# A change to a kernel

A Trainium2 kernel in raw Bass. Each change is traced through the code before it is run; then its result is given, and at the end why.

## The inputs

From the reference program:

~~~python
kernel_name = 'mk_recurrent_d2_jaxref_r8_e3ce61'
~~~

The reference program's inputs, by name, type and shape:

~~~text
L0_attn_x: float32 [16, 256, 128]
L0_attn_phazor: float32 [128, 2]
L0_attn_phazor_init: float32 [128, 2]
L0_attn_last_conv_re: float32 [128]
L0_attn_last_conv_im: float32 [128]
L0_ffn_router_w: float32 [128, 32]
L0_ffn_w_gate: float32 [32, 128, 96]
L0_ffn_w_up: float32 [32, 128, 96]
L0_ffn_w_down: float32 [32, 96, 128]
L0_ffn_sh_gate: float32 [128, 256]
L0_ffn_sh_up: float32 [128, 256]
L0_ffn_sh_down: float32 [256, 128]
L0_ffn_sh_gate_w: float32 [128, 1]
L1_attn_wq: float32 [128, 128]
L1_attn_bq: float32 [128]
L1_attn_wk: float32 [128, 128]
L1_attn_bk: float32 [128]
L1_attn_wv: float32 [128, 128]
L1_attn_bv: float32 [128]
L1_ffn_w_gate: float32 [8, 128]
L1_ffn_w_fc: float32 [8, 64, 128]
L1_ffn_w_proj: float32 [8, 128, 64]
~~~

## The kernel

This version passes the check below. Parts that the changes do not touch are left out, as marked.

~~~python
from contextlib import ExitStack
import concourse.bass as bass
from concourse import mybir
ALU = mybir.AluOpType
ACT = mybir.ActivationFunctionType
AX = mybir.AxisListType
F32 = mybir.dt.float32
BF16 = mybir.dt.bfloat16
I32 = mybir.dt.int32
U32 = mybir.dt.uint32
P = 128
SEQ = 256
NSEQ = 16
NT = NSEQ * SEQ // P
GT = 4
NG = NT // GT
GW = GT * P
E0, I0, TOP0 = 32, 96, 4
ISH = 256
E1, I1 = 8, 64
CH1 = E1 * I1 // P
NH = 2
HT = NT // NH
ST = -(-(HT * P * TOP0 + E0 * (P - 1)) // P // GT) * GT
SG = ST // GT
FSEQ = NSEQ // 2
VW = P + 1
NORM_AT = {0: 3, 4: 4, 6: 5, 8: 6, 10: 7}
BATCHES = ((0, 2), (2, 2), (4, 1), (5, 1), (6, 1), (7, 1))
BT = 8
EARLY = 2
EPS = 1e-5
FIRST = 2
SCALE = float(P) ** -0.5
class Chain:
    def __init__(self, eng, sem):
        self.eng, self.sem, self.n, self.base = eng, sem, 0, 0
    def mark(self, ins):
        self.n += 1
        ins.then_inc(self.sem, 1)
        return self.base + self.n
    def after(self, mark):
        self.eng.wait_ge(self.sem, mark)
    def link(self, ins):
        self.after(self.mark(ins))
    def link_beside(self, step, count):
        done = [0]
        def link(ins):
            m = self.mark(ins)
            if done[0] < count:
                step(done[0])
                done[0] += 1
            self.after(m)
        return link
def turned(b):
    return NORM_AT.get(b)
def summed(b):
    for ahead in (2, 1):
        if b >= 0 and turned(b + ahead) is not None:
            return 2 * turned(b + ahead) + 2 - ahead
    return None
def gated(b):
    if b == -1:
        return 0
    for k, (first, count) in enumerate(BATCHES[1:], 1):
        if turned(b - 2) == first + count - 1:
            return k
    return None
def batch_of(b):
    for k, (first, count) in enumerate(BATCHES):
        if first <= b // 2 < first + count:
            return k, b - 2 * first
def rsqrt_steps(nc, link, y, v, h):
    w = y.shape[-1]
    yi, vi, half, t = y.bitcast(I32), v.bitcast(I32), h[:, 0:w], h[:, w:2 * w]
    link(nc.vector.tensor_scalar(yi, vi, 1, None, ALU.logical_shift_right))
    nc.vector.tensor_scalar(half, v, -0.5, None, ALU.mult)
    link(nc.vector.tensor_scalar(yi, yi, -1.0, float(0x5F3759DF), ALU.mult, ALU.add))
    for _ in range(3):
        link(nc.vector.tensor_tensor(t, y, y, ALU.mult))
        link(nc.vector.tensor_tensor(t, t, half, ALU.mult))
        link(nc.vector.scalar_tensor_tensor(out=y, in0=t, scalar=1.5, in1=y, op0=ALU.add, op1=ALU.mult))
def build(nc, x, phazor, phazor_init, last_re, last_im, router_w, w_gate, w_up, w_down, sh_gate, sh_up,
          sh_down, sh_gate_w, wq, bq, wk, bk, wv, bv, w_gate1, w_fc, w_proj, out):
    slot_rows = [nc.dram_tensor(f"slot_rows{r}", [ST * P, P], F32, kind="Internal").ap() for r in range(NH)]
    expert_rows = [nc.dram_tensor(f"expert_rows{r}", [ST * P, P], F32, kind="Internal").ap() for r in range(NH)]
    slot_groups = [t.rearrange("(g p j) d -> g p (j d)", p=P, j=GT) for t in slot_rows]
    expert_groups = [t.rearrange("(g p j) d -> g p (j d)", p=P, j=GT) for t in expert_rows]
    x_rows = x.rearrange("b (t p) d -> p (b t) d", p=P)
    out_rows = out.rearrange("b (t p) d -> b p t d", p=P)
    ctx = ExitStack()
    with ctx:
        def sb(name, shape, dt=F32):
            return ctx.enter_context(nc.sbuf_tensor(name, shape, dt))
        def sem(name):
            return ctx.enter_context(nc.semaphore(name))
        x_tok = sb("x_tok", [P, NT, P])
        xn_tok = sb("xn_tok", [P, NT, P])
        xnT = sb("xnT", [P, NT * P])
        sh_tok = sb("sh_tok", [P, NT, P])
        w_gu = sb("w_gu", [P, E0, 2 * I0])
        w_dn = sb("w_dn", [I0, E0 * P])
        logits = sb("logits", [P, NT, E0 + 1])
        top_w = sb("top_w", [P, NT * TOP0])
        slot_of = sb("slot_of", [P, NT * TOP0], I32)
        tile_expert = sb("tile_expert", [1, NH * ST], I32)
        ident = sb("ident", [P, P])
        ones = sb("ones", [P, P])
        rw = sb("rw", [P, E0 + 1])
        shg = sb("shg", [P, ISH])
        shu = sb("shu", [P, ISH])
        shd = sb("shd", [P, ISH // P, P])
        sh_gate_t = sb("sh_gate_t", [P, NT])
        raw1 = sb("raw1", [P, 3, P])
        raw_fc = sb("raw_fc", [P, CH1, P])
        raw_pr = sb("raw_pr", [P, E1, I1])
        raw_g1 = sb("raw_g1", [E1, P])
        w1T = sb("w1T", [P, 2 * P + 2])
# ... lines 119 to 210 left out
        ON_POOL = NSEQ - 2
        ps = ctx.enter_context(nc.psum_tensor("ps", [P, 8, 512], F32))
        def bank(n, width=512):
            return ps[:, n, 0:width]
# ... lines 215 to 275 left out
        c_xn_kept = sem("c_xn_kept")
        c_lg = sem("c_lg")
        c_lgs = sem("c_lgs")
        d_qk = sem("d_qk")
        d_v = sem("d_v")
        d_h = sem("d_h")
        d_qks = sem("d_qks")
        d_vs = sem("d_vs")
# ... lines 284 to 307 left out
        N_W = 12
        N_FILL = 6
        RANKS_AFTER, IDS_AFTER = 2, 6
        N = NH * SG
        def half_starts(n):
            return n % SG == 0
        def half_ends(n):
            return n % SG == SG - 1
        def turned_s(n):
            b = EARLY - 1 + n // 2
            return b if n and n % 2 == 0 and b < NSEQ else None
        def norm_step(n):
            since = n - (NH * SG + 1 - 5 * FSEQ // 2)
            return (since // 5, since % 5) if since >= 0 else (0, -1)
        def down_bank(n):
            return 0 if n == N - 1 else 6
        block = ctx.enter_context(nc.Block())
        @block.sync
        def _(sp):
            sp.dma_start(phz[:, 0:2], phazor).then_inc(phazor_in, 16)
            def load_x(r):
                for g in range(r * NG // NH, (r + 1) * NG // NH):
                    sp.dma_start(x_tok[:, g * GT:(g + 1) * GT, :],
                                 x_rows[:, g * GT:(g + 1) * GT, :]).then_inc(x_in[g], 16)
            def fill(r):
                flat = slot_rows[r].rearrange("(p c a n) d -> p c a (n d)", p=P, c=N_FILL, n=GT)
                for c in range(N_FILL):
                    sp.dma_start(flat[:, c, :, :], zeros[:, 0:GW].rearrange("p (a n) -> p a n", a=1)
                                 .to_broadcast([P, ST // GT // N_FILL, GW])).then_inc(filled[r], 16)
# ... lines 337 to 368 left out
            def load(r, it, slot):
                if not (isinstance(it, int) and it < 4 and r == 0):
                    sp.wait_ge(e_xT, r * SG + it - 4 + 1)
                sp.dma_start(rows[slot], slot_groups[r][bass.ds(it, 1), :, :]
                             .rearrange("a p n -> (a p) n")).then_inc(rows_in[slot], 16)
# ... lines 374 to 380 left out
            def store_out(b):
                if b < ON_POOL:
                    sp.wait_ge(p_fin, b + 1)
                else:
                    sp.wait_ge(d_fin, b - ON_POOL + 1)
                sp.dma_start(out_rows[b:b + 1, :, :, :].rearrange("a p t d -> (a p) t d"),
                             fin[:, 2 * b:2 * b + 2, :]).then_inc(stored, 16)
# ... lines 388 to 413 left out
            def scaled(dst, table, by):
                return g.tensor_scalar(dst, table, by, None, ALU.mult)
            def cmul(re, im, ar, ai, br, bi, t0, t1):
                scaled(re, ar, br)
                scaled(im, ai, br)
                scaled(t0, ai, bi)
                chain.link(scaled(t1, ar, bi))
                g.tensor_tensor(re, re, t0, ALU.subtract)
                return g.tensor_tensor(im, im, t1, ALU.add)
# ... lines 423 to 477 left out
        def _(pe):
            pe.wait_ge(pool_c, 1)
            pe.wait_ge(zero_set, 1)
            def warm(times):
                for _ in range(times):
                    pe.matmul(bank(5), ident[:], zeros[:, 0:GW], start=True, stop=True)
            def logits_of(it):
                pe.wait_ge(xT_sb, it + 1)
                if it == 0:
                    pe.wait_ge(rw_in, 32)
                if it >= 2:
                    pe.wait_ge(lg_sb, it - 1)
                for j in range(GT):
                    mm = pe.matmul(ps[:, 2 + it % 2, j * (E0 + 1):(j + 1) * (E0 + 1)],
                                   xnT[:, (it * GT + j) * P:(it * GT + j + 1) * P], rw[:], start=True, stop=True)
                mm.then_inc(lg_ps, 1)
            def ranks(r):
                pe.wait_ge(pool_c, 7)
                w = GT * E0
                for g in range(HT // GT):
                    if r == 0 and g:
                        warm(1)
                    pe.wait_ge(picked_ready, r * HT // GT + g + 1)
# ... lines 501 to 507 left out
            def tile_ids(r):
                pe.wait_ge(ex_ready, r + 1)
                pe.transpose(ps[0:1, 7, 0:ST], tile_ex[0:ST, :], ident[0:ST, 0:ST]).then_inc(exT_row, 1)
            def turn_half(r):
                for it in range(r * NG // NH, (r + 1) * NG // NH):
                    pe.wait_ge(xn_ready, it + 1)
                    if it >= 2:
                        pe.wait_ge(xT_sb, it - 1)
                    for j in range(GT):
                        mm = pe.transpose(ps[:, it % 2, j * P:(j + 1) * P], xn_tok[:, it * GT + j, :], ident[:])
                    mm.then_inc(xT_ps, 1)
                    if it % (NG // NH):
                        logits_of(it - 1)
                logits_of((r + 1) * NG // NH - 1)
# ... lines 522 to 545 left out
            def shared_in(it, u, first=False):
                if not first:
                    pe.wait_ge(sh_hid, it - 1)
                xg = xnT[:, bass.ds(it * SEQ, SEQ)]
                for c in range(2):
                    pe.matmul(ps[:, 2 * u, c * SEQ:(c + 1) * SEQ], shg[:, c * P:(c + 1) * P], xg,
                              start=True, stop=True)
                for c in range(2):
                    mm = pe.matmul(ps[:, 2 * u + 1, c * SEQ:(c + 1) * SEQ], shu[:, c * P:(c + 1) * P], xg,
                                   start=True, stop=True)
                mm.then_inc(sh_ps, 1)
            def shared_out(it, u):
                pe.wait_ge(sh_hid, it + 1)
                if not (isinstance(it, int) and it < 2):
                    pe.wait_ge(sh_done, it - 1)
                for j in range(2):
                    for c in range(2):
                        mm = pe.matmul(ps[:, 4 + u, j * P:(j + 1) * P], hs_h[u][:, c, j * P:(j + 1) * P],
                                       shd[:, c, :], start=(c == 0), stop=(c == 1))
                mm.then_inc(sh_dn, 1)
            def turn_s(b):
                pe.wait_ge(recurred, b + 1)
                if not (isinstance(b, int) and b == 0):
                    pe.wait_ge(s_tok, b)
                for j in range(2):
                    mm = pe.transpose(ps[:, 7, j * P:(j + 1) * P], s_rec[:, j * P:(j + 1) * P], ident[:])
                mm.then_inc(s_ps, 1)
            HS = NSEQ // NH
# ... lines 574 to 598 left out
            def ids(at):
                _, v = nc.values_load_multi_w_load_instructions(
                    tile_expert[0:1, bass.ds(at, GT)], engines=[mybir.EngineType.PE], min_val=0, max_val=E0 - 1,
                    skip_runtime_bounds_check_because="VectorE clamps the ids to E0 - 1")
                return v
            def rows_T(n, slot, fills, first=False):
                pe.wait_ge(rows_in[slot], fills * 16)
                if not first:
                    pe.wait_ge(e_xTs, n)
                for j in range(GT):
                    mm = pe.transpose(ps[:, 0, j * P:(j + 1) * P], rows[slot][:, j * P:(j + 1) * P], ident[:])
                mm.then_inc(e_xT, 1)
            def act_T(n, u, first=False):
                pe.wait_ge(e_act, n + 1)
                if not first:
                    pe.wait_ge(e_aTs, n)
                for j in range(GT):
                    mm = pe.transpose(ps[0:I0, 5, j * P:(j + 1) * P], act[u][:, j, :], ident[:])
                mm.then_inc(e_aT, 1)
            def down(n, u, e, first=False):
                pe.wait_ge(e_aTs, n + 1)
                if not first and n < N - 1:
                    pe.wait_ge(e_out, n)
                for j in range(GT):
                    mm = pe.matmul(ps[:, down_bank(n), j * P:(j + 1) * P], actT[u][:, j * P:(j + 1) * P],
                                   w_dn[:, bass.ds(e[j] * P, P)], start=True, stop=True)
                mm.then_inc(e_dn, 1)
            def gate_up(n, u, e, first=False):
                pe.wait_ge(e_xTs, n + 1)
                if not first:
                    pe.wait_ge(e_act, n - 1)
                for j in range(GT):
                    mm = pe.matmul(ps[:, 1 + 2 * u + j // 2, (j % 2) * 256:(j % 2) * 256 + 2 * I0],
                                   exT[u][:, j * P:(j + 1) * P],
                                   w_gu[:, bass.ds(e[j], 1), :].rearrange("p a n -> p (a n)"),
                                   start=True, stop=True)
                mm.then_inc(e_gu, 1)
            def turn_xn(p):
                pe.wait_ge(c_xn, p + 1)
                for j in range(4):
                    mm = pe.transpose(ps[:, 7, j * P:(j + 1) * P], xn1[:, j, :], ident[:])
                mm.then_inc(c_xnT, 1)
            def gate_logits(p):
                pe.wait_ge(c_xn_kept, p + 1)
                for j in range(4):
                    mm = pe.matmul(ps[:, 7, 2 * SEQ - (4 - j) * E1:2 * SEQ - (3 - j) * E1],
                                   xn_tok[:, p * 4 + j, :], g1T[:], start=True, stop=True)
                return mm
            def turn_between(p):
                if p:
                    pe.wait_ge(c_lgs, p)
                turn_xn(p)
            def logits_between(p):
                gate_logits(p).then_inc(c_lg, 1)
            def first_products():
                logits_between(FSEQ // 2 - 2)
                pe.wait_ge(biases, 2)
                pe.wait_ge(e_act, N - 1)
                project(0)
                pe.wait_ge(c_lgs, FSEQ // 2 - 1)
                values(0)
            def start_half(n):
                rows_T(n, n % 4, n // 4 + 1, n == 0)
                rows_T(n + 1, (n + 1) % 4, (n + 1) // 4 + 1)
                gate_up(n, n % 2, ids(n * GT), n == 0)
            def stage_e(n, turn=None):
                e_down = None if half_starts(n) else ids((n - 1) * GT)
                e_next = None if half_ends(n) else ids((n + 1) * GT)
                if e_next is not None:
                    gate_up(n + 1, (n + 1) % 2, e_next, n == 0)
                if e_next is not None and not half_ends(n + 1):
                    rows_T(n + 2, (n + 2) % 4, (n + 2) // 4 + 1)
                act_T(n, n % 2, n == 0)
                if turn is not None:
                    turn()
                if e_down is not None:
                    down(n - 1, (n - 1) % 2, e_down, n == 1)
                if half_ends(n):
                    down(n, n % 2, ids(n * GT))
            def turned_rows(b):
                return xn_tok[:, b * 2:b * 2 + 2, :]
            def project(b):
                pe.wait_ge(c_xn_kept, b // 2 + 1)
                if b:
                    pe.wait_ge(d_nmx, b)
                pe.matmul(ps[:, 6 if b else 1, 0:SEQ], w1T[:, 0:P], turned_rows(b), start=True, stop=True).then_inc(d_qk, 1)
            def values(b):
                if b:
                    pe.wait_ge(d_vs, b)
                for j in range(2):
                    pe.matmul(ps[:, 7, j * VW:(j + 1) * VW], ones_bf[:], bv_rows[:], start=True, stop=False)
                    mm = pe.matmul(ps[:, 7, j * VW:(j + 1) * VW], turned_rows(b)[:, j, :], w1T[:, P:P + VW],
                                   start=False, stop=True)
                mm.then_inc(d_v, 1)
            for n in range(N):
                q, step = norm_step(n)
                turn = None
                if turned_s(n) is not None:
                    turn = lambda: turn_s(turned_s(n))
                if q and step == 2:
                    turn = lambda: turn_between(q - 1)
                if q and step == 3:
                    turn = lambda: logits_between(q - 1)
                if n == N - 1:
                    turn = first_products
                if half_starts(n):
                    start_half(n)
                stage_e(n, turn)
            def expert_sum(b, u, first):
                pe.wait_ge(d_hs, b + 1)
                if not first:
                    pe.wait_ge(d_moe_read, b)
                for j in range(2):
                    for c in range(CH1):
                        mm = pe.matmul(ps[:, 3, j * P:(j + 1) * P], hg[u][:, c, j * P:(j + 1) * P], prT[:, c, :],
                                       start=(c == 0), stop=(c == CH1 - 1))
                mm.then_inc(d_moe, 1)
            def turn_gates(k):
                pe.wait_ge(d_gate, k + 1)
                for j in range(4 * BATCHES[k][1]):
                    mm = pe.matmul(ps[:, j // 4, (j % 4) * P:(j % 4 + 1) * P],
                                   gate_parts[:, j, :, :].rearrange("p a e -> p (a e)"), ident_bf[:],
                                   start=True, stop=True)
                mm.then_inc(d_gT, 1)
            pe.wait_ge(sel_in, 32)
            pe.wait_ge(biases, 2)
            def scores(b):
                pe.wait_ge(d_qks, b + 1)
                for j in range(2):
                    mm = pe.matmul(ps[:, 6, j * SEQ:(j + 1) * SEQ], key_of[:, j * P:(j + 1) * P], turned_rows(b),
                                   start=True, stop=True)
                mm.then_inc(d_s, 1)
            def hidden_of(b):
                if b:
                    pe.wait_ge(d_hg, b)
                for c in range(CH1):
                    mm = pe.matmul(ps[:, 4 + c // 2, (c % 2) * SEQ:(c % 2 + 1) * SEQ], fcT[:, c, :], turned_rows(b),
                                   start=True, stop=True)
                mm.then_inc(d_h, 1)
            def turn_shares(b):
                pe.wait_ge(d_p, b + 1)
                if b:
                    pe.wait_ge(d_os, b)
                for k in range(2):
                    for j in range(2):
                        mm = pe.transpose(ps[:, 2, k * SEQ + j * P:k * SEQ + (j + 1) * P],
                                          pr[:, j, k * P:(k + 1) * P], ident[:])
                mm.then_inc(d_pT, 1)
            def spread_gates(b, batch, place):
                pe.wait_ge(d_gTs, batch + 1)
                for c in range(CH1):
                    mm = pe.matmul(ps[:, c // 2, (c % 2) * SEQ:(c % 2 + 1) * SEQ], expert_sel[:, c, :],
                                   gT[batch % 2][:, place * SEQ:(place + 1) * SEQ], start=True, stop=True)
                mm.then_inc(d_gb, 1)
            def output(b, u):
                pe.wait_ge(d_pTs, b + 1)
                for j in range(2):
                    for k in range(2):
                        mm = pe.matmul(ps[:, 2, j * P:(j + 1) * P], pT[:, k, j * P:(j + 1) * P],
                                       v_sb[u][:, k, 0:P], start=(k == 0), stop=(k == 1))
                mm.then_inc(d_o, 1)
            pe.wait_ge(e_out, N - 1)
            scores(0)
            pe.wait_ge(e_act, N)
            hidden_of(0)
            pe.wait_ge(e_out, N)
            turn_gates(0)
            for b in range(NSEQ):
                u = b % 2
                if b:
                    hidden_of(b)
                if b:
                    pe.wait_ge(d_hs, b)
                batch, place = batch_of(b)
                if b + 1 < NSEQ:
                    project(b + 1)
                if turned(b - 2) is not None:
                    gate_logits(turned(b - 2))
                if b:
                    expert_sum(b - 1, 1 - u, b == 1)
                if place == 0 and b:
                    turn_gates(batch)
                if b + 1 < NSEQ:
                    values(b + 1)
                turn_shares(b)
                if b:
                    spread_gates(b, batch, place)
                if b + 1 < NSEQ:
                    scores(b + 1)
                if not b:
                    spread_gates(b, batch, place)
                if turned(b - 1) is not None:
                    pe.wait_ge(d_vs, b + 2)
                    turn_xn(turned(b - 1))
                output(b, u)
            expert_sum(NSEQ - 1, 1, False)
        @block.scalar
        def _(sc):
            a = nc.scalar
            chain = Chain(sc, act_link)
            for t, (lo, hi, src) in enumerate(((2, 4, phazor_init),
                                             (4, 5, last_re.rearrange("(d a) -> d a", a=1)),
                                             (5, 6, last_im.rearrange("(d a) -> d a", a=1)))):
                sc.dma_start(phz[:, lo:hi], src).then_inc(phz_in, 16)
            sc.wait_ge(mag_ready, 1)
            sc.wait_ge(pool_c, 7)
            a.activation(cs[:, 4:5], cs[:, 3:4], ACT.Exp).then_inc(exp_ready, 1)
            a.activation(decay_t1[:], iota_t1[:], ACT.Exp, scale=cs[:, 3:4]).then_inc(exp_ready, 1)
            sc.wait_ge(exp_ready, 1)
            steps = iota_t1[:].rearrange("p (a t) -> p a t", a=1).to_broadcast([P, 2, SEQ])
            chain.link(a.activation(decay[:], steps, ACT.Identity, bias=cs[:, 4:5], scale=0.0))
            a.activation(decay[:, :, 0:1], steps[:, :, 0:1], ACT.Copy, scale=0.0).then_inc(decay_ready, 1)
            def copy_logits(it):
                sc.wait_ge(lg_ps, it + 1)
                a.copy(logits[:, it * GT:(it + 1) * GT, :].rearrange("p t e -> p (t e)"),
                       bank(2 + it % 2, GT * (E0 + 1))).then_inc(lg_sb, 1)
            def exp_top(r):
                sc.wait_ge(tw_in, r + 1)
                a.activation(tw[:], tw[:], ACT.Exp).then_inc(tw_exp, 1)
            def copy_half(r):
                for it in range(r * NG // NH, (r + 1) * NG // NH):
                    sc.wait_ge(xT_ps, it + 1)
                    a.copy(xnT[:, it * GW:(it + 1) * GW], bank(it % 2)).then_inc(xT_sb, 1)
                    if it % (NG // NH):
                        copy_logits(it - 1)
                copy_logits((r + 1) * NG // NH - 1)
                sc.wait_ge(lg_sb, (r + 1) * NG // NH)
                a.activation(sh_gate_t[:, r * HT:(r + 1) * HT], logits[:, r * HT:(r + 1) * HT, E0],
                             ACT.Sigmoid).then_inc(sh_gated, 1)
            copy_half(0)
            exp_top(0)
            sc.wait_ge(wT_ps, 4)
            a.copy(w1T[:], bank(2, 2 * P + 2)).then_inc(wT_sb, 1)
            a.copy(fcT[:].rearrange("p a b -> p (a b)"), bank(3)).then_inc(wT_sb, 1)
            a.activation(prT[:].rearrange("p a b -> p (a b)"), bank(4), ACT.Copy, scale=0.5).then_inc(wT_sb, 1)
            a.copy(g1T[:], bank(5, E1))
            a.copy(bv_all, ps[0:3, 5, P:P + VW]).then_inc(wT_sb, 1)
            def stage_s(it, u):
                sc.wait_ge(sh_ps, it + 1)
                if it >= 2:
                    sc.wait_ge(sh_hid, it - 1)
                a.activation(hs_t[u][:].rearrange("p a t -> p (a t)"), bank(2 * u), ACT.Silu).then_inc(sh_silu, 1)
            def copy_s(b):
                sc.wait_ge(s_ps, b + 1)
                a.copy(xnT[:, bass.ds(b * SEQ, SEQ)], ps[:, 7, 0:SEQ]).then_inc(s_tok, 1)
            for it in range(NSEQ):
                if it == NSEQ // NH:
                    copy_half(1)
                    for b in range(EARLY):
                        copy_s(b)
                stage_s(it, it % 2)
                if it == NSEQ // NH + RANKS_AFTER:
                    exp_top(1)
            def copy_xT(n, u):
                sc.wait_ge(e_xT, n + 1)
                if not (isinstance(n, int) and n < 2):
                    sc.wait_ge(e_gu, n - 1)
                a.copy(exT[u], bank(0)).then_inc(e_xTs, 1)
            def silu_gate(n, u):
                sc.wait_ge(e_gu, n + 1)
                if not (isinstance(n, int) and n < 2):
                    sc.wait_ge(e_act, n - 1)
                a.activation(sg[u][:].rearrange("p (a b) i -> p a b i", a=2),
                             ps[:, 1 + 2 * u:3 + 2 * u, :].rearrange("p a (b i) -> p a b i", b=2)[:, :, :, 0:I0],
                             ACT.Silu).then_inc(e_sg, 1)
            def copy_out(n, slot, rnd):
                sc.wait_ge(e_dn, n + 1)
                if not (isinstance(rnd, int) and rnd == 0):
                    sc.wait_ge(e_stored[slot], rnd * 16)
                a.copy(eo[slot], bank(down_bank(n))).then_inc(e_out, 1)
                sc.wait_ge(e_out, n + 1)
                sc.dma_start(expert_groups[n // SG][n % SG:n % SG + 1, :, :].rearrange("a p n -> (a p) n"),
                             eo[slot]).then_inc(e_stored[slot], 16)
            for r in range(NH):
                sc.wait_ge(filled[r], 16 * N_FILL)
            def copy_aT(n, u):
                sc.wait_ge(e_aT, n + 1)
                if not (isinstance(n, int) and n < 2):
                    sc.wait_ge(e_dn, n - 1)
                a.copy(actT[u][:], ps[0:I0, 5, :]).then_inc(e_aTs, 1)
            def silu_f(p):
                sc.wait_ge(c_f, 2 * p + 2)
                a.activation(f_act, f_sb, ACT.Silu).then_inc(c_fact, 1)
            def copy_xn(p):
                sc.wait_ge(c_xnT, p + 1)
                a.copy(xn_tok[:, bass.ds(p * 4, 4), :].rearrange("p a d -> p (a d)"), bank(7)).then_inc(c_xn_kept, 1)
            def copy_gate_logits(p):
                a.copy(lg1[:, bass.ds(p * 4, 4), :].rearrange("p a e -> p (a e)"),
                       ps[:, 7, 2 * SEQ - 4 * E1:2 * SEQ]).then_inc(c_lgs, 1)
            def logits_between(p, count):
                sc.wait_ge(c_lg, count)
                copy_gate_logits(p)
            def start_half(n):
                copy_xT(n, n % 2)
                copy_xT(n + 1, (n + 1) % 2)
                silu_gate(n, n % 2)
            def stage_e(n, turn=None, after=None):
                if not half_ends(n):
                    silu_gate(n + 1, (n + 1) % 2)
                if not half_ends(n) and not half_ends(n + 1):
                    copy_xT(n + 2, n % 2)
                copy_aT(n, n % 2)
                if turn is not None:
                    turn()
                if not half_starts(n):
                    copy_out(n - 1, (n - 1) % 4, (n - 1) // 4)
                if half_ends(n):
                    copy_out(n, n % 4, n // 4)
                if after is not None:
                    after()
            def shift_projected(b):
                sc.wait_ge(d_qk, b + 1)
                if b:
                    sc.wait_ge(d_s, b)
                a.activation(key_of, ps[:, 6 if b else 1, 0:SEQ], ACT.Identity, bias=w1T[:, 2 * P + 1:2 * P + 2],
                             scale=-SCALE).then_inc(d_qks, 1)
            def keep_values(b, u):
                sc.wait_ge(d_v, b + 1)
                if b >= 2:
                    sc.wait_ge(d_o, b - 1)
                a.copy(v_sb[u], ps[:, 7, 0:2 * VW].rearrange("p (a d) -> p a d", a=2)).then_inc(d_vs, 1)
            def first_kept():
                logits_between(FSEQ // 2 - 2, FSEQ // 2 - 1)
                sc.wait_ge(biases, 2)
                shift_projected(0)
                keep_values(0, 0)
            def exponentials(b):
                sc.wait_ge(d_nmx, b + 1)
                for j in range(2):
                    last = a.activation(pr[:, j, :], pr[:, j, :], ACT.Exp,
                                        bias=nmx[:, j:j + 1], scale=-1.0, accum_out=den[:, j:j + 1])
                last.then_inc(d_p, 1)
                if b + 1 < NSEQ:
                    shift_projected(b + 1)
            def gelu(b, u):
                sc.wait_ge(d_h, b + 1)
                if b >= 2:
                    sc.wait_ge(d_moe, b - 1)
                a.activation(hg[u], ps[:, 4:6, :].rearrange("p a (b n) -> p (a b) n", b=2),
                             ACT.Gelu).then_inc(d_hg, 1)
            def tanh_gates(k):
                sc.wait_ge(d_gd, k + 1)
                a.activation(gth[:], gd[:], ACT.Tanh, scale=0.5).then_inc(d_gth, 1)
            for n in range(N):
                q, step = norm_step(n)
                turn = after = None
                if turned_s(n) is not None:
                    turn = lambda: copy_s(turned_s(n))
                if q == 0 and step == 0:
                    sc.wait_ge(sent[0], 16 * HT * TOP0)
                if q and step == 2:
                    turn = lambda: copy_xn(q - 1)
                if q and step == 3:
                    turn = lambda: logits_between(q - 1, q)
                if step == 3:
                    after = lambda: silu_f(q)
                if step == 0 and q == FSEQ // 2 - 1:
                    after = lambda: tanh_gates(0)
                if n == N - 1:
                    turn = first_kept
                    sc.wait_ge(sent[1], 16 * HT * TOP0)
                if half_starts(n):
                    start_half(n)
                stage_e(n, turn, after)
            def tanh_f(p):
                sc.wait_ge(c_f, 2 * p + 2)
                a.activation(f_act, f_sb, ACT.Tanh, scale=0.5).then_inc(c_fact, 1)
            def tanh_moe(b, first):
                sc.wait_ge(d_moe, b + 1)
                if not first:
                    sc.wait_ge(d_moe_read, b)
                a.activation(mth[:], bank(3, SEQ), ACT.Tanh).then_inc(d_mth, 1)
            def weigh_output(b, u):
                sc.wait_ge(d_rden, b + 1)
                sc.wait_ge(d_o, b + 1)
                sc.wait_ge(c_f, b + 1)
                for j in range(2):
                    last = a.activation(sh_tok[:, b * 2 + j, :], ps[:, 2, j * P:(j + 1) * P], ACT.Copy,
                                        scale=rden[:, j:j + 1])
                last.then_inc(d_os, 1)
            sc.wait_ge(biases, 2)
            for b in range(NSEQ):
                u = b % 2
                if b == 0:
                    gelu(b, u)
                    exponentials(b)
                else:
                    exponentials(b)
                    gelu(b, u)
                batch, place = batch_of(b)
                if place == 0:
                    sc.wait_ge(d_gT, batch + 1)
                    n = BATCHES[batch][1]
                    a.copy(gT[batch % 2][:, 0:n * 2 * SEQ],
                           ps[:, 0:n, :].rearrange("p a n -> p (a n)")).then_inc(d_gTs, 1)
                sc.wait_ge(d_pT, b + 1)
                a.copy(pT[:].rearrange("p a b -> p (a b)"), bank(2)).then_inc(d_pTs, 1)
                if turned(b - 2) is not None:
                    sc.wait_ge(d_v, b + 2)
                    copy_gate_logits(turned(b - 2))
                if b + 1 < NSEQ:
                    keep_values(b + 1, 1 - u)
                if b:
                    tanh_moe(b - 1, b == 1)
                if b and gated(b - 1) is not None:
                    tanh_gates(gated(b - 1))
                if turned(b + 1) is not None:
                    tanh_f(turned(b + 1))
                if turned(b - 1) is not None:
                    copy_xn(turned(b - 1))
                weigh_output(b, u)
            tanh_moe(NSEQ - 1, False)
        @block.vector
        def _(dve):
            v = nc.vector
            chain = Chain(dve, dve_link)
            link = chain.link
            v.memset(zeros[:, 0:GW], 0.0).then_inc(zero_set, 1)
            v.memset(ones_bf[:], 1.0)
            v.memset(ones[:], 1.0)
            link(v.memset(not_first, 1.0))
            link(v.memset(not_first[:, :, 0:1], 0.0))
            def row_stats(t):
                if t % GT == 0:
                    dve.wait_ge(x_in[t // GT], 16)
                return v.bn_stats(stats[:, t, :], x_tok[:, t, :])
            def norm0(r, beside=None):
                beside = beside or (lambda k: None)
                T0, T1 = r * HT, (r + 1) * HT
                for t in range(T0, T1):
                    last = row_stats(t)
                    if t % 4 == 3:
                        beside((t - T0) // 4)
                    if t == HT - 2:
                        last.then_inc(stats_done, 1)
                link(last)
                m, va, t = mean[:, T0:T1], var[:, T0:T1], rtmp[:, 0:HT]
                s = stats[:, T0:T1, :]
                link(v.tensor_tensor(t, s[:, :, 1], s[:, :, 4], ALU.subtract))
                v.tensor_tensor(va, s[:, :, 2], s[:, :, 5], ALU.add)
                v.tensor_tensor(m, s[:, :, 1], s[:, :, 4], ALU.add)
                link(v.tensor_tensor(t, t, t, ALU.mult))
                v.tensor_scalar(m, m, 0.5, None, ALU.mult)
                link(v.tensor_scalar(t, t, 0.25, EPS, ALU.mult, ALU.add))
                link(v.scalar_tensor_tensor(out=va, in0=va, scalar=1.0 / P, in1=t, op0=ALU.mult, op1=ALU.add))
                rsqrt_steps(nc, link, rstd[:, T0:T1], va, rtmp[:])
                for t in range(T0, T1):
                    last = v.tensor_scalar(xn_tok[:, t, :], x_tok[:, t, :], mean[:, t:t + 1], rstd[:, t:t + 1],
                                           ALU.subtract, ALU.mult)
                    if t % GT == GT - 1:
                        last.then_inc(xn_ready, 1)
                        beside(4 + (t - T0) // 4)
            def route(r, beside=None):
                beside = beside or (lambda k: None)
                T0 = r * HT
                oh4 = onehot[:].rearrange("p (t k) e -> p t k e", k=TOP0)
                pk4 = picked[:].rearrange("p (t k) e -> p t k e", k=TOP0)
                experts = iota_e[:].rearrange("p (a b e) -> p a b e", a=1, b=1).to_broadcast([P, GT, TOP0, E0])
                for g in range(HT // GT):
                    tiles = slice(g * GT, (g + 1) * GT)
                    dve.wait_ge(lg_sb, r * HT // GT + g + 1)
                    for t in range(g * GT, (g + 1) * GT):
                        last = v.max(top8[:, t, :], logits[:, T0 + t, 0:E0])
                    link(last)
                    for t in range(g * GT, (g + 1) * GT):
                        last = v.max_index(top8_i[:, t, :], top8[:, t, :], logits[:, T0 + t, 0:E0])
                    link(last)
                    if g == HT // GT - 1:
                        v.tensor_tensor(tw[:], top8[:, :, 0:TOP0], top8[:, :, 0:1].to_broadcast([P, HT, TOP0]),
                                        ALU.subtract).then_inc(tw_in, 1)
                    v.tensor_tensor(pk4[:, tiles, :, :], experts, top8_i[:, tiles, 0:TOP0]
                                    .rearrange("p t (k a) -> p t k a", a=1).to_broadcast([P, GT, TOP0, E0]),
                                    ALU.is_equal).then_inc(picked_ready, 1)
                    beside(g)
                dve.wait_ge(rank_ps, 2 * r + 1)
                link(v.tensor_tensor_scan(cum_em.rearrange("p e t -> p (e t)"), not_first.rearrange("p e t -> p (e t)"),
                                          bank(7), 0.0, ALU.mult, ALU.add))
                beside(4)
                link(v.tensor_scalar(cnt_i[:], cum_em[:, :, HT - 1], float(P - 1), None, ALU.add))
                link(v.tensor_scalar(cnt_i[:], cnt_i[:], 7, None, ALU.logical_shift_right))
                link(v.tensor_copy(tiles_e[:], cnt_i[:]))
                link(v.tensor_tensor_scan(tile_end[:], ones[:, 0:E0], tiles_e[:], 0.0, ALU.mult, ALU.add))
                link(v.tensor_tensor(tiles_e[:], tile_end[:], tiles_e[:], ALU.subtract))
                link(v.tensor_scalar(tiles_e[:], tiles_e[:], float(P), None, ALU.mult))
                dve.wait_ge(rank_ps, 2 * r + 2)
                for c, (a, b) in enumerate(((0, FIRST), (FIRST, HT))):
                    link(v.tensor_tensor(cum_em[:, :, a:b], cum_em[:, :, a:b], tiles_e[:]
                                         .rearrange("p (e a) -> p e a", a=1).to_broadcast([P, E0, b - a]), ALU.add))
                    link(v.tensor_tensor(pos[:, a:b, :], ps[:, 6, a * E0:b * E0].rearrange("p (t e) -> p t e", e=E0),
                                         cum_em[:, :, a:b].rearrange("p e t -> p t e"), ALU.add))
                    for k in range(TOP0):
                        last = v.tensor_tensor(oh4[:, a:b, k, :], pk4[:, a:b, k, :], pos[:, a:b, :], ALU.mult)
                    link(last)
                    beside(5 + 2 * c)
                    of = slice(a * TOP0, b * TOP0)
                    link(v.tensor_reduce(top_f[:, of], onehot[:, of, :], AX.X, ALU.add))
                    sl = slot_of[:, (T0 + a) * TOP0:(T0 + b) * TOP0]
                    link(v.tensor_copy(slot_i[:, of], top_f[:, of]))
                    v.tensor_scalar(sl, slot_i[:, of], 9, 9, ALU.logical_shift_right, ALU.logical_shift_left)
                    link(v.tensor_scalar(slot_a[:, of], slot_i[:, of], P - 1, 2, ALU.bitwise_and, ALU.logical_shift_left))
                    link(v.tensor_tensor(sl, sl, slot_a[:, of], ALU.add))
                    link(v.tensor_scalar(slot_a[:, of], slot_i[:, of], 7, GT - 1, ALU.logical_shift_right, ALU.bitwise_and))
# ... lines 1101 to 1124 left out
            def shared_hidden(it):
                u = it % 2
                dve.wait_ge(sh_silu, it + 1)
                if it >= 2:
                    dve.wait_ge(sh_dn, it - 1)
                v.tensor_tensor(hs_h[u][:].rearrange("p a t -> p (a t)"), hs_t[u][:].rearrange("p a t -> p (a t)"),
                                bank(2 * u + 1), ALU.mult).then_inc(sh_hid, 1)
            def shared_gated(it):
                dve.wait_ge(sh_dn, it + 1)
                v.tensor_tensor(sh_tok[:, it * 2:it * 2 + 2, :],
                                ps[:, 4 + it % 2, 0:SEQ].rearrange("p (a d) -> p a d", a=2),
                                sh_gate_t[:, it * 2:it * 2 + 2].rearrange("p (n a) -> p n a", a=1)
                                .to_broadcast([P, 2, P]), ALU.mult).then_inc(sh_done, 1)
            def shared_step(it):
                shared_hidden(it)
                if it % HS:
                    shared_gated(it - 1)
            def twice(row):
                return row.rearrange("p (a t) -> p a t", a=1).to_broadcast([P, 2, SEQ])
            def recurrence(it, turn):
                xg = xnT[:, bass.ds(it * SEQ, SEQ)]
                flat = rec[:].rearrange("p a t -> p (a t)")
                if turn == 0:
                    if not (isinstance(it, int) and it == 0):
                        dve.wait_ge(recurred, it)
                    link(v.tensor_tensor(rec[:], twice(xg), trig[:, :, 0:SEQ], ALU.mult))
# ... lines 1151 to 1153 left out
                else:
                    link(v.tensor_tensor(rec[:, 0, :], rec[:, 0, :], rec[:, 1, :], ALU.add))
                    if not (isinstance(it, int) and it == 0):
                        dve.wait_ge(s_ps, it)
                    v.tensor_tensor(s_rec[:], rec[:, 0, :], past[:], ALU.add).then_inc(recurred, 1)
# ... lines 1159 to 1177 left out
            HS = NSEQ // NH
# ... lines 1179 to 1201 left out
            def hidden(n, u):
                dve.wait_ge(e_sg, n + 1)
                if not (isinstance(n, int) and n < 2):
                    dve.wait_ge(e_aT, n - 1)
                v.tensor_tensor(act[u][:].rearrange("p (a b) i -> p a b i", a=2),
                                sg[u][:].rearrange("p (a b) i -> p a b i", a=2),
                                ps[:, 1 + 2 * u:3 + 2 * u, :].rearrange("p a (b i) -> p a b i", b=2)[:, :, :, I0:2 * I0],
                                ALU.mult).then_inc(e_act, 1)
# ... lines 1210 to 1223 left out
            def sum_experts(b):
                marks = []
                for n in range(2 * TOP0):
                    sum_step(b, n, marks)
            def row(b, j):
                return x_tok[:, b * 2 + j, :]
            def mix(p, tanh):
                dve.wait_ge(c_fact, p + 1)
                if tanh:
                    link(v.scalar_tensor_tensor(out=f_sb, in0=f_act, scalar=1.0, in1=f_sb, op0=ALU.add, op1=ALU.mult))
                dve.wait_ge(s_tok, NSEQ)
                link(v.tensor_tensor(f_sb, f_sb if tanh else f_act, xnT[:, p * 2 * SEQ:(p + 1) * 2 * SEQ]
                                     .rearrange("p (a d) -> p a d", d=P), ALU.mult))
                xb = x_tok[:, p * 4:(p + 1) * 4, :]
                link(v.scalar_tensor_tensor(out=xb, in0=f_sb, scalar=0.5 if tanh else 1.0, in1=xb,
                                            op0=ALU.mult, op1=ALU.add))
            def stats1(p):
                for j in range(4):
                    last = v.bn_stats(st1[:, j, :], row(p * 2, j))
                link(last)
                for j in range(4):
                    last = v.bn_aggr(mv1[:, j, :], st1[:, j, :])
                link(last)
            def rstd1(beside=None):
                marks = []
                lk = link if beside is None else chain.link_beside(lambda n: sum_step(beside, n, marks), 2 * TOP0)
                lk(v.tensor_scalar(v1[:], mv1[:, :, 1], EPS, None, ALU.add))
                rsqrt_steps(nc, lk, r1[:], v1[:], t1[:])
            def norm1(p):
                if p:
                    dve.wait_ge(c_xnT, p)
                for j in range(4):
                    last = v.tensor_scalar(xn1[:, j, :], row(p * 2, j), mv1[:, j, 0:1], r1[:, j:j + 1],
                                           ALU.subtract, ALU.mult)
                last.then_inc(c_xn, 1)
            def each(w, nt):
                return w.rearrange("p (t a) -> p t a", a=1).to_broadcast([P, nt, E1])
            def top_gates(k):
                first, count = BATCHES[k]
                nt = 4 * count
                dve.wait_ge(c_lgs, first + count)
                for t in range(nt):
                    last = v.max(g8[:, t, :], lg1[:, 4 * first + t, :])
                link(last)
                for t in range(nt):
                    last = v.max_index(g8_i[:, t, :], g8[:, t, :], lg1[:, 4 * first + t, :])
                link(last)
                v.tensor_tensor(gd[:, 0:nt], g8[:, 0:nt, 0], g8[:, 0:nt, 1], ALU.subtract).then_inc(d_gd, 1)
                link(v.tensor_copy(g8_f[:, 0:nt, :], g8_i[:, 0:nt, 0:2]))
            def make_gates(k):
                nt = 4 * BATCHES[k][1]
                experts = iota_e[:, 0:E1].rearrange("p (a e) -> p a e", a=1).to_broadcast([P, nt, E1])
                ga, gb, pa = gates[:, 0:nt, :], gates2[:, 0:nt, :], gate_parts[:, 0:nt, :, :]
                v.tensor_tensor(ga, experts, each(g8_f[:, 0:nt, 0], nt), ALU.is_equal)
                link(v.tensor_tensor(gb, experts, each(g8_f[:, 0:nt, 1], nt), ALU.is_equal))
                dve.wait_ge(d_gth, k + 1)
                v.tensor_scalar(gw2[:, 0:nt, 0], gth[:, 0:nt], 0.5, 0.5, ALU.mult, ALU.add)
                link(v.tensor_scalar(gw2[:, 0:nt, 1], gth[:, 0:nt], -0.5, 0.5, ALU.mult, ALU.add))
                v.tensor_tensor(ga, ga, each(gw2[:, 0:nt, 0], nt), ALU.mult)
                link(v.tensor_tensor(gb, gb, each(gw2[:, 0:nt, 1], nt), ALU.mult))
                link(v.tensor_tensor(ga, ga, gb, ALU.add))
                if k:
                    dve.wait_ge(d_gT, k)
                else:
                    dve.wait_ge(parts_zero, 1)
                with nc.allow_low_precision("three bfloat16 parts hold a float32 exactly"):
                    link(v.tensor_copy(pa[:, :, 0, :], ga))
                    link(v.tensor_tensor(ga, ga, pa[:, :, 0, :], ALU.subtract))
                    link(v.tensor_copy(pa[:, :, 1, :], ga))
                    v.tensor_tensor(pa[:, :, 2, :], ga, pa[:, :, 1, :], ALU.subtract).then_inc(d_gate, 1)
            hidden(0, 0)
            for n in range(N):
                q, step = norm_step(n)
                b = turned_s(n + 1)
                if b is not None:
                    recurrence(b, 0)
                elif turned_s(n) is not None:
                    recurrence(turned_s(n), 1)
                if q and step == 0:
                    rstd1()
                if q == FSEQ // 2 - 1 and step == 0:
                    top_gates(0)
                if q and step == 1:
                    norm1(q - 1)
                if step == 1:
                    sum_experts(2 * q)
                if step == 3 and n < N - 1:
                    sum_experts(2 * q + 1)
                if step == 4:
                    mix(q, False)
                    stats1(q)
                if n == SG - 1:
                    split_biases()
                if n + 1 < N:
                    hidden(n + 1, (n + 1) % 2)
            def finish(b):
                dve.wait_ge(d_mth, b + 1)
                rows_b = slice(2 * b, 2 * b + 2)
                flat = fin[:, rows_b, :].rearrange("p a d -> p (a d)")
                v.scalar_tensor_tensor(out=flat, in0=mth[:], scalar=1.0, in1=bank(3, SEQ), op0=ALU.add,
                                       op1=ALU.mult).then_inc(d_moe_read, 1)
                if b >= ON_POOL:
                    dve.wait_ge(d_os, b + 1)
                    dve.wait_ge(d_moe_read, b + 1)
                    link(v.tensor_tensor(fin[:, rows_b, :], fin[:, rows_b, :], sh_tok[:, rows_b, :], ALU.mult))
                    v.tensor_tensor(fin[:, rows_b, :], fin[:, rows_b, :], x_tok[:, rows_b, :],
                                    ALU.add).then_inc(d_fin, 1)
            def least(b, u):
                dve.wait_ge(d_s, b + 1)
                dve.wait_ge(d_vs, b + 1)
                for j in range(2):
                    last = v.tensor_scalar(pr[:, j, :], ps[:, 6, j * SEQ:(j + 1) * SEQ], v_sb[u][:, j, P:VW], None,
                                           ALU.add, ALU.min, accum_out=nmx[:, j:j + 1])
                last.then_inc(d_nmx, 1)
            def gate_hidden(b, u):
                dve.wait_ge(d_gb, b + 1)
                dve.wait_ge(d_hg, b + 1)
                v.tensor_tensor(hg[u], hg[u], ps[:, 0:2, :].rearrange("p a (b n) -> p (a b) n", b=2),
                                ALU.mult).then_inc(d_hs, 1)
            make_gates(0)
            sum_experts(FSEQ - 1)
            least(0, 0)
            mix(FSEQ // 2 - 1, False)
            for b in range(NSEQ):
                u = b % 2
                if b and turned(b) is not None:
                    stats1(turned(b))
                    rstd1(summed(b))
                elif summed(b) is not None:
                    sum_experts(summed(b))
                if b == 0:
                    stats1(turned(b))
                dve.wait_ge(d_p, b + 1)
                if b:
                    dve.wait_ge(d_os, b)
                v.reciprocal(rden[:], den[:]).then_inc(d_rden, 1)
                if b:
                    gate_hidden(b, u)
                if b + 1 < NSEQ:
                    least(b + 1, 1 - u)
                if b == 0:
                    gate_hidden(b, u)
                    rstd1()
                if b:
                    finish(b - 1)
                if b and gated(b - 1) is not None:
                    make_gates(gated(b - 1))
                if gated(b) is not None:
                    top_gates(gated(b))
                if turned(b) is not None:
                    norm1(turned(b))
                if turned(b + 1) is not None:
                    mix(turned(b + 1), True)
            finish(NSEQ - 1)
_INS = ['L0_attn_x', 'L0_attn_phazor', 'L0_attn_phazor_init', 'L0_attn_last_conv_re', 'L0_attn_last_conv_im',
        'L0_ffn_router_w', 'L0_ffn_w_gate', 'L0_ffn_w_up', 'L0_ffn_w_down', 'L0_ffn_sh_gate', 'L0_ffn_sh_up',
        'L0_ffn_sh_down', 'L0_ffn_sh_gate_w', 'L1_attn_wq', 'L1_attn_bq', 'L1_attn_wk', 'L1_attn_bk',
        'L1_attn_wv', 'L1_attn_bv', 'L1_ffn_w_gate', 'L1_ffn_w_fc', 'L1_ffn_w_proj']
_OUTS = [((NSEQ, SEQ, P), 'float32')]
def kernel(**inputs):
    import numpy as _np
    import concourse.bacc as _bacc
    from concourse import mybir as _mybir
    from concourse.bass_utils import run_bass_kernel_spmd as _run
    nc = _bacc.Bacc("TRN2", target_bir_lowering=False, num_devices=1)
    arrays, args = {}, []
    for name in _INS:
        a = _np.ascontiguousarray(inputs[name])
        arrays[f"in_{name}_dram"] = a
        args.append(nc.dram_tensor(f"in_{name}_dram", a.shape, _mybir.dt.from_np(a.dtype), kind="ExternalInput").ap())
    for i, (shape, dtype) in enumerate(_OUTS):
        dt = _mybir.dt.from_np(_np.dtype(dtype))
        args.append(nc.dram_tensor(f"out_{i}_dram", shape, dt, kind="ExternalOutput").ap())
    build(nc, *args)
    r = _run(nc, [arrays], core_ids=[0])
    got = tuple(r.results[0][f"out_{i}_dram"] for i in range(len(_OUTS)))
    return got[0]
~~~

## The check

Each version is built for the chip and then run in the instruction-level simulator with its race detector on. The run must end, and the outputs must be finite and agree with the reference within bounds. A version can fail by a data race, a semaphore race, a deadlock, NaN or inf, wrong values, a read of memory that it has not written, or a refusal by the build. The simulator fills memory that was never written with NaN and refuses most reads of bytes that still belong to an earlier tile. The race detector takes semaphore waits and drains, with what follows from them, as order. Queue order serves between TensorE's matmuls and transposes, except in the row-tile case below; on another engine it does not order a compute instruction's write after an earlier compute instruction's read, whatever the distance. It also counts as data races, when nothing orders them, two engines on one PSUM bank and 32-partition quadrant, reads included; two matmuls from different row tiles of one tiling mode into one bank and quadrant; and two Pool instructions in which different Q7 cores both read or both write the same 16 partitions, the cores being counted from each operand's start partition. A wait on an engine's compute instruction covers its earlier compute instructions. Most reads of SBUF or PSUM bytes last written under another tensor's name are refused, padding included.

## Change 1, to the kernel above

~~~diff
--- before.py
+++ after.py
@@ -25,7 +25,7 @@
 SG = ST // GT
 FSEQ = NSEQ // 2
 VW = P + 1
-NORM_AT = {0: 3, 4: 4, 6: 5, 8: 6, 10: 7}
+NORM_AT = {0: 3, 4: 4, 6: 5, 9: 6, 11: 7}
 BATCHES = ((0, 2), (2, 2), (4, 1), (5, 1), (6, 1), (7, 1))
 BT = 8
 EARLY = 2
@@ -772,12 +772,12 @@
                 batch, place = batch_of(b)
                 if b + 1 < NSEQ:
                     project(b + 1)
-                if turned(b - 2) is not None:
-                    gate_logits(turned(b - 2))
                 if b:
                     expert_sum(b - 1, 1 - u, b == 1)
                 if place == 0 and b:
                     turn_gates(batch)
+                if turned(b - 2) is not None:
+                    pe.wait_ge(c_lgs, turned(b - 2) + 1)
                 if b + 1 < NSEQ:
                     values(b + 1)
                 turn_shares(b)
@@ -791,6 +791,8 @@
                     pe.wait_ge(d_vs, b + 2)
                     turn_xn(turned(b - 1))
                 output(b, u)
+                if turned(b - 1) is not None:
+                    gate_logits(turned(b - 1)).then_inc(c_lg, 1)
             expert_sum(NSEQ - 1, 1, False)
         @block.scalar
         def _(sc):
@@ -993,20 +995,19 @@
                            ps[:, 0:n, :].rearrange("p a n -> p (a n)")).then_inc(d_gTs, 1)
                 sc.wait_ge(d_pT, b + 1)
                 a.copy(pT[:].rearrange("p a b -> p (a b)"), bank(2)).then_inc(d_pTs, 1)
-                if turned(b - 2) is not None:
-                    sc.wait_ge(d_v, b + 2)
-                    copy_gate_logits(turned(b - 2))
                 if b + 1 < NSEQ:
                     keep_values(b + 1, 1 - u)
                 if b:
                     tanh_moe(b - 1, b == 1)
-                if b and gated(b - 1) is not None:
-                    tanh_gates(gated(b - 1))
+                if gated(b) is not None:
+                    tanh_gates(gated(b))
                 if turned(b + 1) is not None:
                     tanh_f(turned(b + 1))
                 if turned(b - 1) is not None:
                     copy_xn(turned(b - 1))
                 weigh_output(b, u)
+                if turned(b - 1) is not None:
+                    logits_between(turned(b - 1), turned(b - 1) + 1)
             tanh_moe(NSEQ - 1, False)
         @block.vector
         def _(dve):
@@ -1364,12 +1365,12 @@
                 if b == 0:
                     gate_hidden(b, u)
                     rstd1()
+                if gated(b) is not None:
+                    top_gates(gated(b))
                 if b:
                     finish(b - 1)
-                if b and gated(b - 1) is not None:
-                    make_gates(gated(b - 1))
                 if gated(b) is not None:
-                    top_gates(gated(b))
+                    make_gates(gated(b))
                 if turned(b) is not None:
                     norm1(turned(b))
                 if turned(b + 1) is not None:
~~~

### Trace

1. The hunks, in order.
- `NORM_AT`: groups 6 and 7 move from b=8, 10 to b=9, 11; `turned`, `summed` and `gated` follow.
- PE: `gate_logits(turned(b - 2))` leaves the head of the trip (bank 7, `c_xn_kept`).
- PE: new `pe.wait_ge(c_lgs, turned(b - 2) + 1)` before `values(b + 1)`.
- PE: `gate_logits(turned(b - 1)).then_inc(c_lg, 1)` after `output`.
- ACT: the `d_v` wait and `copy_gate_logits` are removed; `tanh_gates` takes `gated(b)`; `logits_between(p, p + 1)` follows `weigh_output` (`c_lg`, `c_lgs`, `lg1`).
- DVE: `top_gates(gated(b))` goes before `finish`, `make_gates(gated(b))` after it (`d_gd`, `d_gth`, `d_gT`, `d_gate`).

2. New tables.
- `norm1`: p=3, 4, 5, 6, 7 at b=0, 4, 6, 9, 11.
- `turn_xn`, `copy_xn`, `gate_logits` and the logits copy: b=1, 5, 7, 10, 12.
- New PE wait: b=2, 6, 8, 11, 13, for `c_lgs` 4, 5, 6, 7, 8.
- `gated`: k=1..5 at b=2, 6, 8, 11, 13; `gated(0)` is None because `turned(-2)` is None, so batch 0 is not repeated.
- `turn_gates`: k=1..5 at b=4, 8, 10, 12, 14.
- `summed`: b=2→8, 3→9, 4→10, 5→11, 6→None, 7→12, 8→13, 9→14, 10→15, 11→None. Each of 8..15 appears once, in order.
- `mix` and `tanh_f`: p=4..7 at b=3, 5, 8, 10.

3. Do the `c_lg` counts agree? In the expert loop, n=N−1 gives since=18, q=3, step=3, and `first_products` replaces the turn with p=2. With p=0, 1 from q=1, 2, `c_lg` and `c_lgs` both stand at 3. The new increments give 4 for p=3 up to 8 for p=7, and ACT waits for `turned(b - 1) + 1`, the same numbers. `c_lg` is raised by TensorE alone and `c_lgs` by ScalarE alone, so each value has one meaning. `top_gates(k)` waits for `first + count` = 4, 5, 6, 7, 8, which step 2 delivers one trip earlier.

4. Can two engines meet on bank 7? Trip b=1, then 2:
- `values(2)` writes; `keep_values(2)` reads after `d_v` ≥ 3 and raises `d_vs` to 3.
- `pe.wait_ge(d_vs, b + 2)` = 3, then `turn_xn(3)` writes all 512 columns.
- `copy_xn(3)` waits `c_xnT` ≥ 4, reads, raises `c_xn_kept` to 4.
- `gate_logits(3)` waits `c_xn_kept` ≥ 4 and writes columns 480..511.
- ACT waits `c_lg` ≥ 4, reads those columns, raises `c_lgs` to 4.
- Trip 2: `values(3)` writes columns 0..257. The columns are disjoint, but the Trainium skill's page "PSUM — Partial Sum Buffer" states that two engines on one bank and quadrant collide even at different addresses. `pe.wait_ge(c_lgs, 4)` stands directly before `values(3)`.
Ahead of that wait trip 2 touches banks 4, 5, 6 and 3; `turn_gates` uses `j // 4`, banks 0 and 1. The last case, b=12 then 13, runs alike with `d_vs` 14, `c_xn_kept` 8, `c_lg` 8, `c_lgs` 8. VectorE's printed lines in this loop read banks 0, 1, 3 and 6 only. Every hand-over has its semaphore.

5. Do the accumulation bits survive? `gate_logits` uses `start=True, stop=True` on each matmul, so nothing accumulates, and a start clears bits while leaving the data of the three neighbouring slices. The two-matmul groups of `values` open with `start=True` and no logits matmul falls inside them.

6. What went with the removed blocks? ACT's `wait_ge(d_v, b + 2)` served as the signal for the logits, which `c_lg` now gives; `keep_values(b + 1)` carries its own wait on the same value. PE's `c_xn_kept` wait moved with `gate_logits`, to a point earlier in PE's stream, so it still precedes `values` of the next trip.

7. Is a later normalisation in time for its readers? `project(12)` is issued in PE trip 11 and waits `c_xn_kept` ≥ 7, raised by `copy_xn(6)` in ACT trip 10. `project(14)` in trip 13 waits for 8, raised in ACT trip 12. `turn_xn(6)` in PE trip 10 waits `c_xn` ≥ 7 from DVE trip 9; `turn_xn(7)` in trip 12 waits for 8 from DVE trip 11. `norm1(7)` waits `c_xnT` ≥ 7 from PE trip 10. All producers lie in earlier trips.

8. Does the tighter gate chain close a cycle? Trip 11 is the tightest.
- ACT stops at `tanh_gates(4)` for `d_gd` ≥ 5.
- DVE must first pass `d_p` 12, `d_os` 11, `gate_hidden(11)` (`d_gb` 12, `d_hg` 12) and `least(12)` (`d_s` 13, `d_vs` 13).
- ACT has already issued `exponentials(11)` with `shift_projected(12)`, `gelu(11)` and `keep_values(12)`.
- PE's `spread_gates(11)` needs `d_gTs` 4 (trip 10), `scores(12)` needs `d_qks` 13, and the `c_lgs` 7 wait is met at the end of ACT trip 10.
- `top_gates(4)` raises `d_gd`; `finish(10)` waits `d_mth` 11 from `tanh_moe(10)`, which precedes `tanh_gates`.
- `make_gates(4)` waits `d_gth` 5 and `d_gT` 4 (PE trip 10), and raises `d_gate` to 5 for `turn_gates(4)` in PE trip 12.
At b=8, `make_gates(3)` waits `d_gT` ≥ 3 from `turn_gates(2)` in the same PE trip; that needs `d_gate` 3 from DVE trip 6 and comes before `values(9)`. At b=13, `d_gT` 5 comes from trip 12 and `d_gate` 6 feeds trip 14. No wait points back at its own waiter.

9. Can PE's `gate_logits` hang on ACT? At b=10 ACT passes `tanh_f(7)`, waiting `c_f` ≥ 16, which `sum_experts(15)` gives at the head of DVE trip 10, then `copy_xn(6)`, whose `c_xnT` 7 PE raised before `output(10)`. ACT's `weigh_output(10)` needs `d_o` 11, raised before the logits. At b=5 the figure is `c_f` 12, from `sum_experts(11)`. Both go through.

10. The small gate buffers.
- `gd`: written by `top_gates(k)`; the read in `tanh_gates(k-1)` is covered by `dve.wait_ge(d_gth, k)` in `make_gates(k-1)`.
- `gth`: written after `d_gd` ≥ k+1, a later DVE instruction than the reads in `make_gates(k-1)`. `gd[:]` is read for batch 0 before the loop, as written by `top_gates(0)` with nt=8.
- `g8_f`: the copy ends in `link`, so `make_gates(k)` reads finished data; `finish` between them touches `fin`, `mth` and bank 3.
- `gates`: the unlinked last read in `make_gates(k-1)` is covered by the links of `top_gates(k)`.
- `gate_parts`: closed by `dve.wait_ge(d_gT, k)`.
- `lg1`: tiles 4p..4p+3 are written before `c_lgs` reaches p+1.

11. The moved sums. `mix(6)` at b=8 ends in `link` before `rstd1(14)` at b=9 starts the next pair; `tanh_f(6)` waits `c_f` ≥ 14, a DVE mark later than `mix(5)`'s read of `f_act`, provided `sum_step` raises it from VectorE. `rstd1(None)` at b=6 and 11 takes the `link` branch. `weigh_output(b)` waits `c_f` ≥ b+1; at b=12 that is 13, long met. `sum_step`, the Pool block and the buffer definitions are left out and are not judged here.

12. Weighing. No new shape, operand or allocation appears, the counts match, and no cycle shows in trips 1, 2, 8, 10, 11 or 13. The riskiest new access is ScalarE's read of bank 7 columns 480..511 at the end of a trip against `values` of the next trip; `pe.wait_ge(c_lgs, turned(b - 2) + 1)` closes it. The remaining doubt lies in unprinted lines tied to the shifted `summed` schedule. The version is expected to pass.

Verdict before the run: it passes the check (chance of passing: 84 in 100).

### Result

The version passed the check. It also gave the right result on a Trainium2 chip.

## Why change 1 passed

A near version failed with a data race:

~~~text
PsumBankConflict: PSUM bank conflict (core 0): PE WRITE(ps) and the earlier Activation READ(ps) both use PSUM bank 7, partitions 0-31, and nothing orders them: the earlier instruction is Activation instruction #337 and engine PE is only synchronized with Activation instructions through #334.
Prior Instruction I-7662 : ACT TensorCopy wait:S[c_lg]>=4 out=[dt.float32@lg1_set+96:[[256, 128], [1, 32]]] in=[dt.float32@ps_set+4064:[[4096, 128], [1, 32]]]  update:S[c_lgs]++1
[cut]
~~~

From that version to this one:

~~~diff
--- before.py
+++ after.py
@@ -777,4 +777,6 @@
                 if place == 0 and b:
                     turn_gates(batch)
+                if turned(b - 2) is not None:
+                    pe.wait_ge(c_lgs, turned(b - 2) + 1)
                 if b + 1 < NSEQ:
                     values(b + 1)
~~~

The weakest place is PSUM bank 7. ScalarE's new `logits_between(turned(b - 1), turned(b - 1) + 1)` reads columns 480..511 at the end of a trip, and TensorE's `values(b + 1)` writes columns 0..257 in the next one. The Trainium skill's page "PSUM — Partial Sum Buffer" gives the rule: two engines on one bank and 32-partition quadrant collide even on disjoint columns, so a semaphore must order them.

The line that does so is `pe.wait_ge(c_lgs, turned(b - 2) + 1)`, placed directly before `values(b + 1)`. At b=2 it waits for 4, the value that the copy for p=3 raises.

The near version lacks that wait and stops with a conflict on bank 7, partitions 0-31. Its prior instruction, I-7662, waits `S[c_lg]>=4` and reads `ps_set+4064`, which is 7×512+480: the copy for p=3, into `lg1_set+96` (3×4×8). The message cuts the TensorE write; it is likely the first matmul of `values(3)`. PE was synchronized through #334, three instructions before #337, likely `copy_xn(3)`, with the two activations of `weigh_output(1)` between them.

Before the change, the copy stood ahead of `keep_values(b + 1, 1 - u)` on ScalarE, so `pe.wait_ge(d_vs, b)` in `values` covered it. The move put the copy after that increment. The near version on a chip: not run.

The trace in hindsight. Step 4 decided it, naming the bank 7 pair and the `c_lgs` wait. Two steps bear a recount. Step 3 says "n=N−1 gives since=18, q=3, step=3". The parenthesis is `N + 1 - 20` = N−19, so since=18, and this holds. Step 4 says trip 2 "touches banks 4, 5, 6 and 3", which also holds. Step 6 missed the cover that was lost: `d_vs` had ordered the old copy before the next write to bank 7. Step 11 rested on the left-out `sum_step` raising `c_f`. The passes in the simulator and on the chip settle that doubt for these inputs.

To carry over. When a PSUM read moves in its engine's stream, find which existing semaphore increment used to follow it, and check that the next TensorE write to that bank still waits on something that proves the read complete, such as an increment on the read itself or on a later compute instruction of its engine, even if the columns are disjoint.
